# A change to a kernel

A Trainium2 kernel in raw Bass. Each change is traced through the code before it is run; then its result is given, and at the end why.

## The inputs

From the reference program:

~~~python
kernel_name = 'mk_gnn_resnorm_d1_gnn_r8_8d9e11'
_drawn_inputs = setup_inputs
def setup_inputs(seed: int=0):
    np.random.seed(seed)
    _w = jnp.asarray
    def _rec_inputs():
        import jax
        import jax.numpy as jnp
        _gk = jax.random.key(seed)
        x = -0.000202 + 1 * jax.random.normal(jax.random.fold_in(_gk, 1), (6250, 256), jnp.float32)
        src = jax.random.randint(jax.random.fold_in(_gk, 2), (200000,), 0, 6250, jnp.int32)
        dst = jax.random.randint(jax.random.fold_in(_gk, 3), (200000,), 0, 6250, jnp.int32)
        _o = jnp.argsort(dst, stable=True)
        src = src[_o]
        dst = dst[_o]
        return (x, src, dst)
    x, src, dst = _rec_inputs()
    def _L0_gnn_setup():
        import jax, jax.numpy as jnp
        import numpy as np
        N_NODES = 3125
        N_EDGES = 50000
        D = 256
        key = jax.random.key(seed)
        k1, k2, k3, k4, k5 = jax.random.split(key, 5)
        feat = jax.random.normal(k1, (N_NODES, D), dtype=jnp.float32)
        src = jax.random.randint(k2, (N_EDGES,), 0, N_NODES, dtype=jnp.int32)
        dst = jax.random.randint(k3, (N_EDGES,), 0, N_NODES, dtype=jnp.int32)
        a = float(np.sqrt(6.0 / (D + D)))
        W1 = jax.random.uniform(k4, (D, D), minval=-a, maxval=a, dtype=jnp.float32)
        W2 = jax.random.uniform(k5, (D, D), minval=-a, maxval=a, dtype=jnp.float32)
        b = jnp.zeros((D,), dtype=jnp.float32)
        return {'feat': feat, 'W1': W1, 'W2': W2, 'b': b, 'src': src, 'dst': dst}
    _L0_gnn_all = _L0_gnn_setup()
    _L0_gnn_in = {k: v for k, v in _L0_gnn_all.items() if k in ('W1', 'W2', 'b')}
    del _L0_gnn_all
    return {'x': x, 'src': src, 'dst': dst, 'L0_gnn_W1': _L0_gnn_in['W1'], 'L0_gnn_W2': _L0_gnn_in['W2'], 'L0_gnn_b': _L0_gnn_in['b']}
def setup_inputs(seed=0):
    import zlib
    import numpy as np
    out = dict(_drawn_inputs(seed))
    spreads = {'L0_gnn_b': (0.0, 0.8)}
    factors = {'L0_gnn_W2': 5.306}
    for name, (base, spread) in spreads.items():
        noise = np.random.default_rng([zlib.crc32(name.encode()), seed]).standard_normal(out[name].shape)
        drawn = base * np.exp(spread * noise) if base else spread * noise
        out[name] = jnp.asarray(drawn.astype(out[name].dtype))
    for name, factor in factors.items():
        out[name] = (out[name] * factor).astype(out[name].dtype)
    return out
~~~

## The kernel

This version passes the check below. Parts that the changes do not touch are left out, as marked.

~~~python
from contextlib import ExitStack
import concourse.bass as bass
from concourse import mybir
F32 = mybir.dt.float32
F32R = mybir.dt.float32r
BF16 = mybir.dt.bfloat16
I32 = mybir.dt.int32
F16 = mybir.dt.float16
ALU = mybir.AluOpType
ACT = mybir.ActivationFunctionType
AX_X = mybir.AxisListType.X
P = 128
TILES = 8
UNIT = 2
RING = 7
QUARTERS = 4
W = 48
NEAR = 3
LAG = 2
GATHER_BLOCKS = 16
FIRST_SLOT = 17
SLOTS_A_GROUP = (79, 10)
LIST_N = 2
LISTS_W = 4
LIST_STEP = 32
# ... lines 26 to 41 stand in the diff
HOT_RING = 3
PAIR_RING = 4
SPAN = 7
BATCH = 4
SLOTS = 8
def build(nc, x, src, dst, w1, w2, bias, src_t, dst_t, starts, spans, out):
    N, D = x.shape
    E = src.shape[0]
    H = D // P
    BLOCKS = -(-N // P)
    BG = GATHER_BLOCKS
    BD = BLOCKS - BG
    ROWS_LAST = N - (BLOCKS - 1) * P
    HIST_GROUPS = -(-E // (P * HT))
    GROUPS = BG * QUARTERS + 1
    TT = HIST_GROUPS * HT
    GT = -(-(GROUPS + 1) // QUARTERS) * QUARTERS * TILES
    WN = LISTS_W * LIST_N
    WT = LISTS_W
    WB = P // WN
    HT2 = HOT_WINDOWS * WT
    BATCHES = BD * WB // HOT_WINDOWS
    LISTS_B = WB * WT
    SETS = -(-BLOCKS * LISTS_B // P)
    GSETS = BG * LISTS_B // P
    DSETS = SETS - GSETS
    ND0 = BG * P
    LKEYS = LIST_N * BLOCKS
    KEYS = LISTS_W * LKEYS
    TAB = DSETS * P
# ... lines 72 to 81 left out
    with ctx:
        def sb(name, shape, dt):
            return ctx.enter_context(nc.sbuf_tensor(name, shape, dt))
        def sem(name):
# ... lines 86 to 91 stand in the diff
        iota_bps = iota_w[:, P // 2:P].bitcast(BF16)
        w1_sb = sb("w1_sb", [P, H, D], F32)
        w2_sb = sb("w2_sb", [P, H, D], F32)
        bias_sb = sb("bias_sb", [P, D], F32)
# ... lines 96 to 106 stand in the diff
        s_basep = sem("s_basep"); s_setup = sem("s_setup"); s_bcast = sem("s_bcast")
        s_widx = sem("s_widx"); s_wrow = [sem(f"s_wrow{i}") for i in range(SETS)]; s_wkey = sem("s_wkey"); s_lowbits = sem("s_lowbits"); s_lowf = sem("s_lowf")
        s_wtr = sem("s_wtr"); s_wtc = sem("s_wtc"); s_hot1 = sem("s_hot1")
# ... lines 110 to 112 left out
        s_ya = sem("s_ya"); s_p0 = sem("s_p0"); s_r = sem("s_r"); s_p1 = sem("s_p1"); s_p2 = sem("s_p2")
        s_high = sem("s_high")
# ... lines 115 to 121 stand in the diff
            return tables.enter_context(nc.sbuf_tensor(name, shape, dt))
        words = sbt("words", [P, SETS * 2 * P], I32)
        wbits = sbt("wbits", [P, 2, DSETS, P], I32)
# ... lines 125 to 132 left out
        in_set = sbt("in_set", [P, ROW_CHUNKS, SETS], BF16)
        before_set = sbt("before_set", [P, ROW_CHUNKS, SETS], BF16)
        tables.close()
# ... lines 136 to 145 stand in the diff
                return ph1.enter_context(nc.sbuf_tensor(name, shape, dt))
# ... lines 147 to 157 stand in the diff
            held_i = sb1("held_i", [1, GT // TILES], I32)
            held = sb1("held", [1, GT // TILES], F32)
            near = sb1("near", [1, GT // TILES], F32)
            in_reach = sb1("in_reach", [1, GROUPS], F32)
            widx = sb1("widx", [P, SETS], I32)
            hist = ExitStack()
            def sbh(name, shape, dt):
# ... lines 165 to 171 stand in the diff
            iota_i = sbh("iota_i", [P, P], I32)
            start_i = sbh("start_i", [P, P], I32)
            start_h = sbh("start_h", [P, P], F16)
# ... lines 175 to 180 stand in the diff
            lo_step = sbh("lo_step", [P, 2, HT, P], BF16)
            hi_hot1 = sbh("hi_hot1", [P, HI_RING, HT, HI_COLS], BF16)
# ... lines 183 to 186 left out
            def ps1(name, shape):
                return ph1.enter_context(nc.psum_tensor(name, shape, F32))
            base_ps = ps1("base_ps", [P, 512])
# ... lines 190 to 196 stand in the diff
            stepped = sorted(signed + pooled)
            list_batches = ([(k, s, min(4, SETS - s)) for s in range(GSETS, SETS, 4) for k in range(2)]
                            + [(0, s, min(4, GSETS - s)) for s in range(0, GSETS, 4)])
# ... lines 200 to 202 left out
            with nc.Block() as block:
                @block.sync
                def _(sp):
                    sp.dma_start(starts_i[:, :], starts[:, :]).then_inc(s_starts, 16)
                    sp.dma_start(src_i[:, :], src_t[:, :]).then_inc(s_src, 16)
                    sp.dma_start(dst_f[:, :], dst_t[:, 0:GT]).then_inc(s_dst, 16)
                    sp.dma_start(xs[:, 0:BLOCKS - 1, :],
                                 x[0:(BLOCKS - 1) * P, :].rearrange("(c p) d -> p c d", p=P)).then_inc(s_x, 16)
                    sp.wait_ge(s_pad, 1)
                    sp.dma_start(xs[0:ROWS_LAST, BLOCKS - 1, :], x[(BLOCKS - 1) * P:N, :]).then_inc(s_x, 16)
# ... lines 213 to 222 left out
                def _(pool):
# ... lines 224 to 226 left out
                    nc.gpsimd.iota(held_i[0:1, :], pattern=[[P, GT // TILES // QUARTERS], [0, QUARTERS]], base=-LAG * P,
                                   channel_multiplier=0)
# ... lines 229 to 232 left out
                    nc.gpsimd.memset(xs[:, BLOCKS - 1, :], 0.0)
# ... lines 234 to 239 stand in the diff
                    pool.wait_ge(s_widx, 1)
                    nc.gpsimd.nop(nofuse=True)
                    for s in range(SETS):
                        nc.gpsimd.indirect_dma_start(
                            out=words[:, s * 2 * P:(s + 1) * 2 * P], out_offset=None, in_=spans[:, :],
# ... lines 245 to 250 stand in the diff
                        pool.wait_ge(s_differ, at + 1)
                    pool.wait_ge(s_iotab, 1)
                    for i, g in enumerate(pooled):
                        pool.wait_ge(s_pairs1, 2 * (sum(g * HT >= t1 for _, t1 in PAIR_PARTS) + 1))
# ... lines 255 to 263 left out
                def _(dve):
                    n = [0]
                    def link(ins):
                        n[0] += 1
                        ins.then_inc(s_setup, 1)
                        dve.wait_ge(s_setup, n[0])
# ... lines 270 to 281 left out
                    for c0, c1 in BELOW_PARTS:
                        nc.vector.tensor_tensor(starts_below[:, c0:c1, :],
                                                start_h[:, :].unsqueeze(1).to_broadcast([P, c1 - c0, P]),
                                                row_h[:, 1, c0:c1].unsqueeze(2).to_broadcast([P, c1 - c0, P]),
                                                ALU.is_gt).then_inc(s_below, 1)
                    dve.wait_ge(s_src, 16)
                    for t0, t1 in PAIR_PARTS:
                        nc.vector.tensor_single_scalar(bits[:, 0, t0:t1], src_i[:, t0:t1], P - 1, ALU.bitwise_and)
                        nc.vector.tensor_single_scalar(bits[:, 1, t0:t1], src_i[:, t0:t1], 7,
                                                       ALU.arith_shift_right).then_inc(s_bits, 1)
                    nc.vector.tensor_scalar(iota_half[:, :], iota_i[:, :], 0.5, None, ALU.add)
                    nc.vector.tensor_copy(iota_b[:, :], iota_i[:, :]).then_inc(s_iotab, 1)
                    dve.wait_ge(s_iotab, 1)
# ... lines 295 to 301 stand in the diff
                                            ).then_inc(s_widx, 1)
                    def factor_hots(g):
                        part = sum(g * HT >= t1 for _, t1 in PAIR_PARTS)
                        dve.wait_ge(s_pairs1, 2 * (part + 1))
                        at = slice(g * HT, (g + 1) * HT)
# ... lines 307 to 323 left out
                    def gather_tables():
# ... lines 325 to 329 left out
                        for k in range(2):
                            nc.vector.tensor_tensor(rel[:, :, k].rearrange("p (g t) -> p g t", t=TILES),
                                                    dst_f[:, :].rearrange("p (g t) -> p g t", t=TILES),
                                                    base_ps[:, 0:GT // TILES].unsqueeze(2)
                                                    .to_broadcast([P, GT // TILES, TILES]), ALU.subtract)
# ... lines 335 to 386 stand in the diff
                    link(nc.vector.reciprocal(rs[:, :], rtmp[:, :]))
                    link(nc.vector.tensor_tensor(rtmp[:, :], rs[:, :], rs[:, :], ALU.mult))
# ... lines 389 to 391 left out
                    nc.vector.tensor_tensor(rs[:, :], rs[:, :], rtmp[:, :], ALU.mult).then_inc(s_rs, 1)
# ... lines 393 to 400 stand in the diff
                        dve.wait_ge(s_high, c + 1)
                        nc.vector.tensor_tensor(yp[:, b0:b1, D:HALVES * D], xs[:, b0:b1, :],
                                                yp[:, b0:b1, 0:D].bitcast(F32), ALU.subtract)
                    def remainder(c):
# ... lines 405 to 408 left out
                        nc.vector.tensor_tensor(rest[:, c % 2, 0:b1 - b0, :], xs[:, b0:b1, :],
                                                stage[:, c % STAGE, 0:b1 - b0, 0:D], ALU.subtract).then_inc(s_r, 1)
                    def last_part(c):
                        b0, b1 = X_CHUNKS[c]
# ... lines 413 to 440 stand in the diff
                        act.wait_ge(s_bits, i + 1)
# ... lines 442 to 449 left out
                    def steps(i):
# ... lines 451 to 456 left out
                        else:
# ... lines 458 to 460 left out
                            for t in range(HT):
                                last = nc.scalar.activation(lo_step[:, k % 2, t, :], iota_b[:, :], ACT.Sign,
                                                            bias=half_lo[:, g * HT + t:g * HT + t + 1])
                        last.then_inc(s_step, 1)
                    def list_table(b):
                        k, s, m = list_batches[b]
                        act.wait_ge(s_wtr, b + 1)
                        into = tab[:, k, (s - GSETS) * P:(s - GSETS + m) * P] if s >= GSETS else tab_g[:, s * P:(s + m) * P]
                        nc.scalar.copy(into, wt_ps[:, b % 2, 0:m * P]).then_inc(s_wtc, 1)
                    for i in range(len(stepped)):
                        if i == kept_by[0] - 1:
                            act.wait_ge(s_lowbits, 1)
                            nc.scalar.copy(wkey[:, GSETS:, 0, :], wbits[:, 0, :, :]).then_inc(s_lowf, 1)
                        for b in range(len(list_batches)):
# ... lines 475 to 480 stand in the diff
                    nc.scalar.activation(rtmp[:, :], deg[:, :], ACT.Sqrt).then_inc(s_sqrt, 1)
# ... lines 482 to 507 left out
                def _(pe):
# ... lines 509 to 523 left out
                    def histogram(g):
                        pe.wait_ge(s_hot1, g + 1)
                        if g in stepped:
                            pe.wait_ge(s_step, stepped.index(g) + 1)
                            into, low = step_ps, (lo_hotp[:, pooled.index(g) % G_RING, :, :] if g in pooled
                                                  else lo_step[:, signed.index(g) % 2, :, :])
                        else:
                            into, low = hist_ps, lo_hot1[:, plain.index(g) % 2, :, :]
# ... lines 532 to 534 left out
                        last.then_inc(s_hist, 1)
# ... lines 536 to 549 stand in the diff
                            turn_lists(turn_at[g])
# ... lines 551 to 553 left out
                    pe.wait_ge(s_stepsum, 1)
# ... lines 555 to 569 stand in the diff
                return ph2.enter_context(nc.sbuf_tensor(name, shape, dt))
# ... lines 571 to 586 stand in the diff
            stats = sb2("stats", [P, 2, 6], F32)
            mv = sb2("mv", [P, 2, 2], F32)
# ... lines 589 to 598 left out
            emb_ps = ps2("emb_ps", [P, 512])
# ... lines 600 to 612 left out
            s_g0 = sem("s_g0")
# ... lines 614 to 619 stand in the diff
            CW = H * W
            UNITS = TILES // UNIT
            SPLIT = [BLOCKS * i // WB for i in range(WB + 1)]
            DENSE = 1
# ... lines 624 to 627 left out
            ACC_AFTER = 3
# ... lines 629 to 635 left out
            def gathered_from(b):
                at = group_slot(last_group(b + LAG)) + ACC_AFTER
# ... lines 638 to 652 left out
            ends = sorted([((d + 2) * WB, DENSE, d) for d in range(BD)] + [(gathered_from(b), 0, b) for b in range(BG)])
# ... lines 654 to 656 left out
            end_of = {(k, b): n for n, (_, k, b) in enumerate(ends)}
            def ends_due(u, after):
                return [end_at[u - after]] if u - after in end_at else []
# ... lines 660 to 665 stand in the diff
                @block.sync
                def _(sp):
                    def load(n):
                        at, m = node_block(n) * P, rows_in(n)
                        sp.dma_start(xb[0:m, n % 2, :], x[at:at + m, :]).then_inc(s_xb[n % 2], 16)
                    load(0)
                    load(1)
                    for n in range(len(ends)):
                        at, m = node_block(n) * P, rows_in(n)
                        sp.wait_ge(s_o, n + 1)
                        sp.dma_start(out[at:at + m, :], emb[0:m, n % 2, :]).then_inc(s_out[n % 2], 16)
                        if n + 2 < len(ends):
                            load(n + 2)
                    for k in range(2):
                        sp.wait_ge(s_out[k], 16 * len(range(k, len(ends), 2)))
                @block.gpsimd
                def _(pool):
# ... lines 683 to 700 left out
                def _(act):
# ... lines 702 to 718 left out
                    def block_sums(b):
                        j = b + LAG
                        act.wait_ge(s_near, j)
                        if b >= 1:
                            act.wait_ge(s_g0, b)
                        nc.scalar.copy(gb[:, :, :], gT[:, (j % 2) * H:(j % 2) * H + H, 0:P]).then_inc(s_gb, 1)
                    def low_sums(n):
                        _, _, b = ends[n]
                        at = node_block(n)
# ... lines 728 to 730 left out
                        nc.scalar.activation(low_sum[:, :], g_ps[:, b % 2, D:HALVES * D], ACT.Copy,
                                             scale=rs[:, at:at + 1]).then_inc(s_lowsum, 1)
                    def copy_uvT(n):
                        act.wait_ge(s_uvT, n + 1)
                        if n >= 1:
                            act.wait_ge(s_prod, n)
                        nc.scalar.copy(uvT[:, :, :], uvT_ps[:, :].rearrange("p (h n) -> p h n", n=P)
                                       ).then_inc(s_uvc, 1)
# ... lines 739 to 745 stand in the diff
                    def row_std(n):
# ... lines 747 to 770 left out
                def _(pe):
# ... lines 772 to 815 left out
                    def turn_sums(b):
                        pe.wait_ge(s_gb, b + 1)
                        if b >= 1:
                            pe.wait_ge(s_uv, end_of[0, b - 1] + 1)
                        pe.wait_ge(s_acc, sum(slot <= gathered_at[b] for slot in slots))
                        for h in range(H):
                            last = nc.tensor.transpose(grp_ps[:, GAT + h * P:GAT + (h + 1) * P], gb[:, h, :], ident[:, :])
                        last.then_inc(s_g0, 1)
# ... lines 824 to 832 left out
                    def weights(n):
# ... lines 834 to 839 stand in the diff
                                                        start=(i == 0 and h == 0), stop=(i == 1 and h == H - 1))
                        last.then_inc(s_prod, 1)
# ... lines 842 to 857 left out
                def _(dve):
# ... lines 859 to 867 left out
                    def accumulate(g):
# ... lines 869 to 871 left out
                        base = nc.vector.value_load(base_i[0:1, g:g + 1], min_val=0, max_val=NEAR * P)
# ... lines 873 to 877 left out
                        at = gT[:, (j % 2) * H:(j % 2) * H + H, bass.ds(base, W)]
                        nc.vector.tensor_tensor(at, at, grp_ps[:, 0:CW].rearrange("p (h w) -> p h w", h=H),
                                                ALU.add).then_inc(s_acc, 1)
# ... lines 881 to 888 left out
                    def place_hots(Q, k):
                        dve.wait_ge(s_pairs, Q + 1)
# ... lines 891 to 897 stand in the diff
                        if k == 1:
                            last.then_inc(s_lo, 1)
                    links = [0]
                    def link(ins):
                        links[0] += 1
                        ins.then_inc(s_v, 1)
                        dve.wait_ge(s_v, links[0])
                    def sums(n):
                        _, k, b = ends[n]
                        e, at = n % 2, node_block(n)
                        if k == DENSE:
                            dve.wait_ge(s_lowsum, b + 1)
                        else:
                            dve.wait_ge(s_g0, b + 1)
                        dve.wait_ge(s_xb[e], (n // 2 + 1) * 16)
                        if n >= 1:
                            dve.wait_ge(s_uvT, n)
                        if k == DENSE:
                            nc.vector.scalar_tensor_tensor(out=uv[:, 1, :], in0=g_ps[:, b % 2, 0:D],
                                                           scalar=rs[:, at:at + 1], in1=low_sum[:, :],
                                                           op0=ALU.mult, op1=ALU.add).then_inc(s_whole, 1)
                            dve.wait_ge(s_whole, b + 1)
                            nc.vector.tensor_tensor(uv[:, 0, :], uv[:, 1, :], xb[:, e, :], ALU.add)
                            nc.vector.tensor_tensor(uv[:, 1, :], uv[:, 1, :], xb[:, e, :], ALU.mult).then_inc(s_uv, 1)
                        else:
                            g_in = grp_ps[:, GAT:GAT + D]
                            nc.vector.scalar_tensor_tensor(out=uv[:, 0, :], in0=g_in, scalar=rs[:, at:at + 1],
# ... lines 925 to 933 stand in the diff
                                                            in1=bias_sb[:, :], op0=ALU.mult, op1=ALU.add))
                        nc.vector.scalar_tensor_tensor(out=emb[:, e, :], in0=emb[:, e, :], scalar=0.01,
                                                       in1=emb[:, e, :], op0=ALU.mult, op1=ALU.max).then_inc(s_emb, 1)
                    def residual(n):
# ... lines 938 to 946 left out
                        nc.vector.tensor_scalar(veps[:, e:e + 1], mv[:, e, 1:2], 1e-5, None, ALU.add).then_inc(s_var, 1)
                    def layer_norm(n):
# ... lines 949 to 951 left out
                        nc.vector.tensor_scalar(emb[:, e, :], emb[:, e, :], mv[:, e, 0:1], rstd[:, e:e + 1],
                                                ALU.subtract, ALU.mult).then_inc(s_o, 1)
# ... lines 954 to 956 left out
                    for u in range(ALL):
# ... lines 958 to 962 left out
                        if u in hot_at:
# ... lines 964 to 969 stand in the diff
                            if g % QUARTERS == 0:
# ... lines 971 to 981 left out
        with ph3:
# ... lines 983 to 1044 left out
            with nc.Block() as block:
# ... lines 1046 to 1150 left out
                def _(dve):
                    with when_general(nc.vector):
# ... lines 1153 to 1159 left out
                        def link(ins, n, at):
                            ins.then_inc(q_v, 1)
                            dve.wait_ge(q_v, n * LINKS3 + at)
# ... lines 1163 to 1202 left out
                        nc.vector.sem_inc(q_emb, 1)
# ... lines 1204 to 1210 left out
def kernel(**inputs):
# ... lines 1212 to 1221 left out
    edges = {k: _np.asarray(inputs[k]) for k in ('src', 'dst')}
    E = edges['src'].shape[0]
    rows = -(-E // LIST_STEP)
# ... lines 1225 to 1231 stand in the diff
                    ('dst_t', padded['dst'].reshape(tiles, P).T.astype(_np.float32)),
                    ('starts', starts), ('spans', spans)):
# ... lines 1234 to 1241 left out
~~~

## The check

Each version is built for the chip and then run in the instruction-level simulator with its race detector on. The run must end, and the outputs must be finite and agree with the reference within bounds. A version can fail by a data race, a semaphore race, a deadlock, NaN or inf, wrong values, a read of memory that it has not written, or a refusal by the build. The simulator fills memory that was never written with NaN and refuses most reads of bytes that still belong to an earlier tile. The race detector takes semaphore waits and drains, with what follows from them, as order. Queue order serves between TensorE's matmuls and transposes, except in the row-tile case below; on another engine it does not order a compute instruction's write after an earlier compute instruction's read, whatever the distance. It also counts as data races, when nothing orders them, two engines on one PSUM bank and 32-partition quadrant, reads included; two matmuls from different row tiles of one tiling mode into one bank and quadrant; and two Pool instructions in which different Q7 cores both read or both write the same 16 partitions, the cores being counted from each operand's start partition. A wait on an engine's compute instruction covers its earlier compute instructions. Most reads of SBUF or PSUM bytes last written under another tensor's name are refused, padding included.

## Change 1, to the kernel above

~~~diff
--- before.py
+++ after.py
@@ -26,16 +26,16 @@
 PAD_ID = 8191
 PARTS = 3
 HALVES = 2
-X_CHUNKS = ((0, 4), (4, 11), (11, 18), (18, 25), (25, 32), (32, 39), (39, 45), (45, 49))
+X_CHUNKS = ((0, 2), (2, 8), (8, 14), (14, 20), (20, 26), (26, 32), (32, 38), (38, 44), (44, 49))
 STAGE = 3
 HT = 16
 HI_COLS = 50
 HI_RING = 6
 G_RING = 3
 FIRST_TURNS = 'VVVSVVVSVVS' * 2
-LATER_TURNS = 'VGVSVGVVGVSGVVGV'
+LATER_TURNS = 'VGVGVVGVSVGVGVGV'
 TABLES_AT = 8
-KEYS_AT = 16
+KEYS_AT = 22
 TURN_STEP = 2
 LAST_SOONER = 3
 HOT_WINDOWS = 2
@@ -86,6 +86,8 @@
             return ctx.enter_context(nc.semaphore(name))
         ident = sb("ident", [P, P], F32)
         ones_b = sb("ones_b", [P, 1], BF16)
+        minus_b = sb("minus_b", [P, 1], BF16)
+        ones_f = sb("ones_f", [P, 1], F32)
         numbers = ExitStack()
         iota_w = numbers.enter_context(nc.psum_tensor("iota_w", [P, 512], F32))
         iota_ps = iota_w[:, 0:P // 2].bitcast(F16)
@@ -96,11 +98,15 @@
         idx_tab = sb("idx_tab", [P, GT], I32)
         rel = sb("rel", [P, GT, 2], F16)
         base_i = sb("base_i", [1, GT // TILES], I32)
-        tab = sb("tab", [P, 2, TAB], F16)
+        tab = sb("tab", [P, 2, TAB], BF16)
+        tab_g = sb("tab_g", [P, GSETS * P], BF16)
+        steps_at = sb("steps_at", [P, 2, LIST_N], BF16)
         rs = sb("rs", [P, BLOCKS], F32)
         has = sb("has", [P, BLOCKS], F32)
         general = sb("general", [1, 1], I32)
         reached = sb("reached", [1, 1], F32)
+        met = sb("met", [P, 2], F32)
+        degrees = sb("degrees", [P, BLOCKS], F32)
         s_iota = sem("s_iota"); s_pad = sem("s_pad"); s_const = sem("s_const"); s_w = sem("s_w")
         s_starts = sem("s_starts"); s_src = sem("s_src"); s_dst = sem("s_dst")
         s_x = sem("s_x")
@@ -115,7 +121,7 @@
         s_differ = sem("s_differ"); s_bits = sem("s_bits"); s_pairs1 = sem("s_pairs1"); s_half = sem("s_half")
         s_step = sem("s_step"); s_steps = sem("s_steps"); s_stepsum = sem("s_stepsum")
         s_below = sem("s_below")
-        s_mask = sem("s_mask"); s_masks = sem("s_masks"); s_indeg = sem("s_indeg"); s_insum = sem("s_insum"); s_inall = sem("s_inall"); s_flag = sem("s_flag")
+        s_limits = sem("s_limits"); s_tables = sem("s_tables"); s_square = sem("s_square"); s_met = sem("s_met")
         s_ystore = [sem(f"s_ystore{i}") for i in range(STAGE)]
         tables = ExitStack()
         def sbt(name, shape, dt):
@@ -136,10 +142,6 @@
         yp = sb("yp", [P, BLOCKS, HALVES * D], F32R)
         wedge = words[:, :].rearrange("p (s k e) -> p s k e", k=2, s=SETS)
         wkey = words[:, :].bitcast(F32).rearrange("p (s k e) -> p s k e", k=2, s=SETS)
-        MASKS = LIST_N * SETS * P // 2
-        masks = words[:, 0:MASKS].bitcast(BF16).rearrange("p (l i) -> p l i", i=LIST_N)
-        mine, met = (words[:, MASKS + i * GT:MASKS + i * GT + GROUPS * TILES].bitcast(F32) for i in range(2))
-        assert MASKS + 2 * GT <= SETS * 2 * P
         ph1 = ExitStack()
         with ph1:
             def sb1(name, shape, dt):
@@ -147,11 +149,9 @@
             xs = sb1("xs", [P, BLOCKS, D], F32)
             deg = sb1("deg", [P, BLOCKS], F32)
             rtmp = sb1("rtmp", [P, BLOCKS], F32)
-            degrees = sb1("degrees", [P, BLOCKS], F32)
-            met_sum = sb1("met_sum", [P, 1], F32)
-            in_sums = sb1("in_sums", [P, 2], F32)
-            in_edges = sb1("in_edges", [P, 1], F32)
-            ones_f = sb1("ones_f", [P, 1], F32)
+            limits = sb1("limits", [P, 3], F32)
+            offset = sb1("offset", [P, GROUPS * TILES], F32)
+            side = sb1("side", [P, GROUPS * TILES], BF16)
             ones = sb1("ones", [1, P], F32)
             thr_i = sb1("thr_i", [P, SETS], I32)
             thr = sb1("thr", [P, SETS], F32)
@@ -165,7 +165,6 @@
                 return hist.enter_context(nc.sbuf_tensor(name, shape, dt))
             dst_f = sbh("dst_f", [P, GT], F32)
             starts_i = sbh("starts_i", [P, ROW_CHUNKS], I32)
-            tab_g = sbh("tab_g", [P, GSETS * P], F16)
             iota_b = sbh("iota_b", [P, P], BF16)
             iota_h = sbh("iota_h", [P, P], F16)
             iota_half = sbh("iota_half", [P, P], BF16)
@@ -175,6 +174,7 @@
             ones_w = sbh("ones_w", [P, P], BF16)
             zeros_b = sbh("zeros_b", [P, P], BF16)
             differ = sbh("differ", [P, P], F32)
+            ident_b = sbh("ident_b", [P, P], F32)
             step_sums = sbh("step_sums", [P, BLOCKS], F32)
             lo_hot1 = sbh("lo_hot1", [P, 2, HT, P], BF16)
             lo_hotp = sbh("lo_hotp", [P, G_RING, HT, P], BF16)
@@ -190,7 +190,6 @@
             hist_ps = ps1("hist_ps", [P, 512])
             below_ps = ps1("below_ps", [P, 512])
             step_ps = ps1("step_ps", [P, 512])
-            in_ps = ps1("in_ps", [P, 512])
             wt_ps = ps1("wt_ps", [P, 2, 512])
             turns = (FIRST_TURNS + LATER_TURNS * HIST_GROUPS)[:HIST_GROUPS]
             signed, pooled, plain = ([g for g in range(HIST_GROUPS) if turns[g] == of] for of in 'SGV')
@@ -234,6 +233,8 @@
                     nc.gpsimd.memset(ident[:, :], 0.0)
                     nc.gpsimd.memset(ones_b[:, :], 1.0)
                     nc.gpsimd.memset(ones_f[:, :], 1.0)
+                    nc.gpsimd.memset(minus_b[:, :], -1.0)
+                    nc.gpsimd.memset(ident_b[:, :], 0.0)
                     nc.gpsimd.memset(differ[:, :], 0.0)
                     nc.gpsimd.drain().then_inc(s_pad, 1)
                     pool.wait_ge(s_pad, 1)
@@ -245,6 +246,15 @@
                             in_offset=bass.IndirectOffsetOnAxis(ap=widx[:, s:s + 1], axis=0)).then_inc(s_wrow[s], 16)
                     nc.gpsimd.affine_select(out=ident[:, :], in_=ident[:, :], compare_op=ALU.not_equal, fill=1.0,
                                             base=0, pattern=[[-1, P]], channel_multiplier=1).then_inc(s_const, 1)
+                    nc.gpsimd.affine_select(out=ident_b[:, :], in_=ident_b[:, :], compare_op=ALU.not_equal,
+                                            fill=float(BLOCKS), base=0, pattern=[[-1, P]], channel_multiplier=1
+                                            ).then_inc(s_const, 1)
+                    for i in range(2):
+                        for k in range(LIST_N):
+                            nc.gpsimd.memset(steps_at[:, i, k:k + 1], float((i + k) * BLOCKS))
+                    for i, limit in enumerate((-(W - 1) / 2, (W / 2) ** 2, ND0 - 0.5)):
+                        last = nc.gpsimd.memset(limits[:, i:i + 1], limit)
+                    last.then_inc(s_limits, 1)
                     for at, (base, fill) in enumerate(((0, 0.5), (1, -0.5), (-(P - 1), 0.5))):
                         nc.gpsimd.affine_select(out=differ[:, :], in_=differ[:, :], compare_op=ALU.not_equal, fill=fill,
                                                 base=base, pattern=[[-1, P]], channel_multiplier=1).then_inc(s_differ, 1)
@@ -295,7 +305,7 @@
                     nc.vector.tensor_copy(iota_w[:, 0:P // 2], iota_h[:, :].bitcast(F32))
                     nc.vector.tensor_copy(iota_w[:, P // 2:P], iota_b[:, :].bitcast(F32)).then_inc(s_iotap, 1)
                     dve.wait_ge(s_iotap, 1)
-                    nc.vector.tensor_copy(thr[:, :], thr_i[:, :])
+                    nc.vector.tensor_scalar(thr[:, :], thr_i[:, :], -1.0, None, ALU.mult)
                     link(nc.vector.tensor_copy(held[0:1, :], held_i[0:1, :]))
                     dve.wait_ge(s_bcast, 1)
                     nc.vector.tensor_scalar(widx[:, :], below_ps[:, 0:SETS], -1.0, 0.0, ALU.add, ALU.max
@@ -335,52 +345,23 @@
                         link(nc.vector.tensor_scalar(in_reach[:, :], near[0:1, 0:GROUPS], float(P), float(NEAR * P),
                                                      ALU.max, ALU.min))
                         link(nc.vector.tensor_tensor(in_reach[:, :], in_reach[:, :], near[0:1, 0:GROUPS], ALU.is_equal))
-                        link(nc.vector.reduce_sum(reached[0:1, :], in_reach[:, :], axis=AX_X))
+                        nc.vector.reduce_sum(reached[0:1, :], in_reach[:, :], axis=AX_X).then_inc(s_tables, 1)
                     def list_keys():
                         for i in range(SETS):
                             dve.wait_ge(s_wrow[i], 16)
                         nc.vector.tensor_single_scalar(wbits[:, 0, :, :], wedge[:, GSETS:, 0, :], P - 1, ALU.bitwise_and)
-                        nc.vector.tensor_single_scalar(wbits[:, 1, :, :], wedge[:, GSETS:, 0, :], 7, ALU.arith_shift_right)
-                        link(nc.vector.tensor_tensor(wkey[:, :, 1, :], wedge[:, :, 1, :],
-                                                     thr[:, :].unsqueeze(2).to_broadcast([P, SETS, P]), ALU.subtract))
+                        link(nc.vector.tensor_single_scalar(wbits[:, 1, :, :], wedge[:, GSETS:, 0, :], 7,
+                                                            ALU.arith_shift_right))
                         nc.vector.sem_inc(s_lowbits, 1)
-                        link(nc.vector.tensor_scalar(wkey[:, :, 1, :], wkey[:, :, 1, :], -1.0, float(LIST_N),
-                                                     ALU.max, ALU.min))
                         nc.vector.scalar_tensor_tensor(out=wkey[:, GSETS:, 1, :], in0=wkey[:, GSETS:, 1, :],
                                                        scalar=float(BLOCKS), in1=wbits[:, 1, :, :],
                                                        op0=ALU.mult, op1=ALU.add).then_inc(s_wkey, 1)
-                    def list_masks():
-                        dve.wait_ge(s_wtc, len(list_batches))
-                        for at, keys, step in ((slice(0, GSETS * P), tab_g[:, :], 1.0),
-                                               (slice(GSETS * P, SETS * P), tab[:, 0, :], float(BLOCKS))):
-                            nc.vector.tensor_single_scalar(masks[:, at, 1], keys, step, ALU.is_ge).then_inc(s_mask, 1)
-                        for i, (at, keys, step) in enumerate(((slice(0, GSETS * P), tab_g[:, :], 1.0),
-                                                              (slice(GSETS * P, SETS * P), tab[:, 0, :], float(BLOCKS)))):
-                            dve.wait_ge(s_mask, i + 1)
-                            nc.vector.scalar_tensor_tensor(out=masks[:, at, 0], in0=keys, scalar=0.0, in1=masks[:, at, 1],
-                                                           op0=ALU.is_ge, op1=ALU.subtract).then_inc(s_mask, 1)
-                        for i, (at, keys, step) in enumerate(((slice(0, GSETS * P), tab_g[:, :], 1.0),
-                                                              (slice(GSETS * P, SETS * P), tab[:, 0, :], float(BLOCKS)))):
-                            dve.wait_ge(s_mask, i + 3)
-                            last = nc.vector.scalar_tensor_tensor(out=masks[:, at, 1], in0=keys, scalar=LIST_N * step,
-                                                                  in1=masks[:, at, 1], op0=ALU.is_lt, op1=ALU.mult)
-                        last.then_inc(s_masks, 1)
-                    def edges_met():
-                        dve.wait_ge(s_masks, 1)
-                        link(nc.vector.tensor_single_scalar(mine[:, :], dst_f[:, 0:GROUPS * TILES], float(ND0), ALU.is_lt))
-                        link(nc.vector.scalar_tensor_tensor(out=met[:, :], in0=rel[:, 0:GROUPS * TILES, 0], scalar=0.0,
-                                                            in1=mine[:, :], op0=ALU.is_ge, op1=ALU.mult))
-                        link(nc.vector.scalar_tensor_tensor(out=mine[:, :], in0=rel[:, 0:GROUPS * TILES, 0],
-                                                            scalar=float(W), in1=met[:, :], op0=ALU.is_lt, op1=ALU.mult))
-                        link(nc.vector.reduce_sum(met_sum[:, :], mine[:, :], axis=AX_X))
                     for g in range(HIST_GROUPS):
                         if g == TABLES_AT:
                             gather_tables()
                         if g == KEYS_AT:
                             list_keys()
                         factor_hots(g)
-                    list_masks()
-                    edges_met()
                     dve.wait_ge(s_histall, 1)
                     nc.vector.tensor_scalar(deg[:, :], hist_ps[:, 0:BLOCKS], 1.0, None, ALU.max).then_inc(s_deg, 1)
                     dve.wait_ge(s_sqrt, 1)
@@ -393,8 +374,6 @@
                     dve.wait_ge(s_rs, 1)
                     def high_half(c):
                         b0, b1 = X_CHUNKS[c]
-                        if c == 0:
-                            dve.wait_ge(s_indeg, 1)
                         nc.vector.tensor_copy(yp[:, b0:b1, 0:D], xs[:, b0:b1, :]).then_inc(s_high, 1)
                     def low_half(c):
                         b0, b1 = X_CHUNKS[c]
@@ -413,28 +392,13 @@
                         dve.wait_ge(s_p1, c + 1)
                         nc.vector.tensor_tensor(stage[:, c % STAGE, 0:b1 - b0, 2 * D:3 * D], rest[:, c % 2, 0:b1 - b0, :],
                                                 stage[:, c % STAGE, 0:b1 - b0, D:2 * D], ALU.subtract).then_inc(s_p2, 1)
-                    def in_degrees():
-                        dve.wait_ge(s_indeg, 1)
-                        nc.vector.tensor_copy(degrees[:, :], in_ps[:, 0:BLOCKS])
-                        link(nc.vector.tensor_scalar(has[:, :], in_ps[:, 0:BLOCKS], 0.0, None, ALU.is_gt))
-                        nc.vector.reduce_sum(in_sums[:, 0:1], degrees[:, :], axis=AX_X)
-                        link(nc.vector.reduce_sum(in_sums[:, 1:2], degrees[:, BG:], axis=AX_X))
-                        link(nc.vector.tensor_tensor(in_sums[:, 0:1], in_sums[:, 0:1], in_sums[:, 1:2], ALU.add))
-                        nc.vector.tensor_tensor(in_edges[:, :], in_sums[:, 0:1], met_sum[:, :], ALU.add).then_inc(s_insum, 1)
-                    def flag():
-                        dve.wait_ge(s_inall, 1)
-                        nc.vector.tensor_scalar(general[0:1, :], in_ps[0:1, P:P + 1], reached[0:1, 0:1],
-                                                float(2 * E + GROUPS), ALU.add, ALU.not_equal).then_inc(s_flag, 1)
                     for c in range(CHUNKS):
                         remainder(c)
                         high_half(c)
                         if c >= 1:
                             last_part(c - 1)
                         low_half(c)
-                        if c == 4:
-                            in_degrees()
                     last_part(CHUNKS - 1)
-                    flag()
                 @block.scalar
                 def _(act):
                     for i, (t0, t1) in enumerate(PAIR_PARTS):
@@ -475,6 +439,16 @@
                             if kept_by[b] == i:
                                 list_table(b)
                         steps(i)
+                    act.wait_ge(s_tables, 1)
+                    act.wait_ge(s_limits, 1)
+                    nc.scalar.activation(offset[:, :], rel[:, 0:GROUPS * TILES, 0], ACT.Square, bias=limits[:, 0:1]
+                                         ).then_inc(s_square, 1)
+                    nc.scalar.activation(side[:, :], dst_f[:, 0:GROUPS * TILES], ACT.Sign, scale=-1.0,
+                                         bias=limits[:, 2:3], accum_out=met[:, 0:1]).then_inc(s_met, 1)
+                    act.wait_ge(s_square, 1)
+                    act.wait_ge(s_met, 1)
+                    nc.scalar.activation(side[:, :], offset[:, :], ACT.Sign, scale=-1.0, bias=limits[:, 1:2],
+                                         accum_out=met[:, 1:2]).then_inc(s_met, 1)
                     act.wait_ge(s_steps, 1)
                     nc.scalar.copy(step_sums[:, :], step_ps[:, 0:BLOCKS]).then_inc(s_stepsum, 1)
                     act.wait_ge(s_deg, 1)
@@ -536,14 +510,20 @@
                     def turn_lists(b):
                         k, s, m = list_batches[b]
                         if b == 0:
-                            pe.wait_ge(s_const, 1)
+                            pe.wait_ge(s_const, 2)
                             pe.wait_ge(s_wkey, 1)
                             pe.wait_ge(s_lowf, 1)
                         if b >= 2:
                             pe.wait_ge(s_wtc, b - 1)
                         for i in range(m):
-                            last = nc.tensor.transpose(wt_ps[:, b % 2, i * P:(i + 1) * P],
-                                                       wkey[:, s + i, 1 - k, :], ident[:, :])
+                            into = wt_ps[:, b % 2, i * P:(i + 1) * P]
+                            if k == 1:
+                                last = nc.tensor.transpose(into, wkey[:, s + i, 0, :], ident[:, :])
+                            else:
+                                nc.tensor.matmul(into, wkey[:, s + i, 1, :], ident[:, :] if s >= GSETS else ident_b[:, :],
+                                                 start=True, stop=False)
+                                last = nc.tensor.matmul(into, thr[:, s + i:s + i + 1].to_broadcast([P, P]), ident_b[:, :],
+                                                        start=False, stop=True)
                         last.then_inc(s_wtr, 1)
                     for g in range(HIST_GROUPS):
                         if g in turn_at:
@@ -555,15 +535,6 @@
                     pe.wait_ge(s_differ, 3)
                     nc.tensor.matmul(hist_ps[:, 0:BLOCKS], differ[:, :], step_sums[:, :],
                                      start=False, stop=True).then_inc(s_histall, 1)
-                    pe.wait_ge(s_masks, 1)
-                    for b in range(BLOCKS):
-                        last = nc.tensor.matmul(in_ps[:, b:b + 1],
-                                                masks[:, b * LISTS_B:(b + 1) * LISTS_B, :].rearrange("p l i -> p (l i)"),
-                                                ones_b[:, :], start=True, stop=True)
-                    last.then_inc(s_indeg, 1)
-                    pe.wait_ge(s_insum, 1)
-                    nc.tensor.matmul(in_ps[0:1, P:P + 1], in_edges[:, :], ones_f[:, :],
-                                     start=True, stop=True).then_inc(s_inall, 1)
         ph2 = ExitStack()
         with ph2:
             def sb2(name, shape, dt):
@@ -571,16 +542,19 @@
             def ps2(name, shape, dt=F32):
                 return ph2.enter_context(nc.psum_tensor(name, shape, dt))
             hot = sb2("hot", [P, 2, TILES, W], BF16)
-            pairs = sb2("pairs", [P, PAIR_RING, 2, HT2, 2], F16)
-            lo_hot = sb2("lo_hot", [P, HOT_RING, HT2, P], F16)
-            key_hot = sb2("key_hot", [P, HOT_RING, HT2, LKEYS], F16)
+            pairs = sb2("pairs", [P, PAIR_RING, 2, HT2, 2], BF16)
+            lo_hot = sb2("lo_hot", [P, HOT_RING, HT2, P], BF16)
+            key_hot = sb2("key_hot", [P, HOT_RING, HT2, LKEYS], BF16)
+            masks = sb2("masks", [P, 2, 2, LISTS_B, LIST_N], BF16)
+            tally = sb2("tally", [P, 3], F32)
+            edges = sb2("edges", [P, 1], F32)
             gb = sb2("gb", [P, H, P], F32)
             xb = sb2("xb", [P, 2, D], F32)
             low_sum = sb2("low_sum", [P, D], F32)
             uv = sb2("uv", [P, 2, D], F32)
             uvT = sb2("uvT", [P, 2 * H, P], F32)
             emb = sb2("emb", [P, 2, D], F32)
-            squares = sb2("squares", [P, D], BF16)
+            squares = gb[:, 0, :].bitcast(BF16)
             ss = sb2("ss", [P, 2], F32)
             nrm = sb2("nrm", [P, 2], F32)
             inv = sb2("inv", [P, 2], F32)
@@ -614,6 +588,7 @@
             s_uv = sem("s_uv"); s_uvT = sem("s_uvT"); s_uvc = sem("s_uvc"); s_prod = sem("s_prod")
             s_emb = sem("s_emb"); s_sq = sem("s_sq"); s_norm = sem("s_norm"); s_v = sem("s_v")
             s_var = sem("s_var"); s_std = sem("s_std"); s_o = sem("s_o")
+            s_mask = sem("s_mask"); s_tally = sem("s_tally"); s_flag = sem("s_flag")
             s_xb = [sem("s_xb0"), sem("s_xb1")]
             s_out = [sem("s_out0"), sem("s_out1")]
             GAT = 192
@@ -660,6 +635,11 @@
             def node_block(n):
                 _, k, b = ends[n]
                 return b + BG if k == DENSE else b
+            couples = sorted((end_of[k, b], k, tuple(range(b, min(b + 2, count))))
+                             for k, count in ((0, BG), (DENSE, BD)) for b in range(0, count, 2))
+            assert all(at >= i for i, (at, _, _) in enumerate(couples))
+            TALLY = len(couples)
+            FLAG = TALLY + 1
             def rows_in(n):
                 return ROWS_LAST if node_block(n) == BLOCKS - 1 else P
             with nc.Block() as block:
@@ -739,7 +719,10 @@
                     def row_norm(n):
                         e = n % 2
                         act.wait_ge(s_emb, n + 1)
-                        nc.scalar.activation(squares[:, :], emb[:, e, :], ACT.Square, accum_out=ss[:, e:e + 1]
+                        read = sum(ends[end_of[0, b]][0] <= ends[n][0] + 10 for b in range(BG))
+                        if read:
+                            act.wait_ge(s_g0, read)
+                        nc.scalar.activation(squares, emb[:, e, :], ACT.Square, accum_out=ss[:, e:e + 1]
                                              ).then_inc(s_sq, 1)
                         act.wait_ge(s_sq, n + 1)
                         nc.scalar.activation(nrm[:, e:e + 1], ss[:, e:e + 1], ACT.Sqrt).then_inc(s_norm, 1)
@@ -834,6 +817,16 @@
                         pe.wait_ge(s_uvc, n + 1)
                         if n >= 1:
                             pe.wait_ge(s_emb, n)
+                        if n < TALLY:
+                            pe.wait_ge(s_mask, n + 1)
+                            for j, _ in enumerate(couples[n][2]):
+                                for i, sign in enumerate((ones_b, minus_b)):
+                                    nc.tensor.matmul(emb_ps[:, D + j:D + j + 1],
+                                                     masks[:, j, i, :, :].rearrange("p l k -> p (l k)"), sign[:, :],
+                                                     start=(i == 0), stop=(i == 1))
+                        if n == FLAG:
+                            pe.wait_ge(s_tally, 1)
+                            nc.tensor.matmul(emb_ps[0:1, D:D + 1], edges[:, :], ones_f[:, :], start=True, stop=True)
                         for i, w in enumerate((w1_sb, w2_sb)):
                             for h in range(H):
                                 last = nc.tensor.matmul(emb_ps[:, 0:D], uvT[:, i * H + h, :], w[:, h, :],
@@ -891,7 +884,7 @@
                         cols, hots = ((LKEYS, key_hot), (P, lo_hot))[k]
                         last = nc.vector.tensor_tensor(
                             hots[:, Q % HOT_RING, :, :].rearrange("p t (c two) -> p t c two", two=2),
-                            iota_ps[:, 0:cols].rearrange("p (c two) -> p c two", two=2).unsqueeze(1)
+                            iota_bps[:, 0:cols].rearrange("p (c two) -> p c two", two=2).unsqueeze(1)
                             .to_broadcast([P, HT2, cols // 2, 2]),
                             pairs[:, Q % PAIR_RING, k, :, :].unsqueeze(2).to_broadcast([P, HT2, cols // 2, 2]),
                             ALU.is_equal)
@@ -925,9 +918,38 @@
                                                            in1=xb[:, e, :], op0=ALU.mult, op1=ALU.add)
                             nc.vector.scalar_tensor_tensor(out=uv[:, 1, :], in0=g_in, scalar=rs[:, at:at + 1],
                                                            in1=xb[:, e, :], op0=ALU.mult, op1=ALU.mult).then_inc(s_uv, 1)
+                    def list_masks(n):
+                        if n >= 1:
+                            dve.wait_ge(s_prod, n)
+                        _, k, blocks = couples[n]
+                        keys = tab[:, 0, :] if k == DENSE else tab_g
+                        for j, b in enumerate(blocks):
+                            last = nc.vector.tensor_tensor(
+                                masks[:, j, :, :, :],
+                                keys[:, b * LISTS_B:(b + 1) * LISTS_B].unsqueeze(1).unsqueeze(3)
+                                .to_broadcast([P, 2, LISTS_B, LIST_N]),
+                                steps_at[:, :, :].unsqueeze(2).to_broadcast([P, 2, LISTS_B, LIST_N]), ALU.is_ge)
+                        last.then_inc(s_mask, 1)
+                    def in_degrees(n):
+                        if n < TALLY:
+                            _, k, blocks = couples[n]
+                            at = slice(blocks[0] + BG, blocks[-1] + BG + 1) if k == DENSE else slice(blocks[0], blocks[-1] + 1)
+                            nc.vector.tensor_copy(degrees[:, at], emb_ps[:, D:D + len(blocks)])
+                            link(nc.vector.tensor_scalar(has[:, at], emb_ps[:, D:D + len(blocks)], 0.0, None, ALU.is_gt))
+                        if n == TALLY:
+                            nc.vector.reduce_sum(tally[:, 0:1], degrees[:, :], axis=AX_X)
+                            nc.vector.reduce_sum(tally[:, 1:2], degrees[:, BG:], axis=AX_X)
+                            link(nc.vector.tensor_tensor(tally[:, 2:3], met[:, 0:1], met[:, 1:2], ALU.add))
+                            link(nc.vector.scalar_tensor_tensor(out=tally[:, 2:3], in0=tally[:, 2:3], scalar=0.5,
+                                                                in1=tally[:, 0:1], op0=ALU.mult, op1=ALU.add))
+                            nc.vector.tensor_tensor(edges[:, :], tally[:, 2:3], tally[:, 1:2], ALU.add).then_inc(s_tally, 1)
+                        if n == FLAG:
+                            nc.vector.tensor_scalar(general[0:1, :], emb_ps[0:1, D:D + 1], reached[0:1, 0:1],
+                                                    float(2 * E + GROUPS), ALU.add, ALU.not_equal).then_inc(s_flag, 1)
                     def embed(n):
                         e, at = n % 2, node_block(n)
                         dve.wait_ge(s_prod, n + 1)
+                        in_degrees(n)
                         if n >= 2:
                             dve.wait_ge(s_out[e], n // 2 * 16)
                         link(nc.vector.scalar_tensor_tensor(out=emb[:, e, :], in0=emb_ps[:, 0:D], scalar=has[:, at:at + 1],
@@ -964,6 +986,8 @@
                             one_hots(hot_at[u])
                         for n in ends_due(u, SUMS_AFTER):
                             sums(n)
+                            if n < TALLY:
+                                list_masks(n)
                         if u in acc_at:
                             accumulate(acc_at[u])
                             g = acc_at[u] + 1
@@ -1225,7 +1249,8 @@
     tiles = -(-E // (P * HT)) * HT
     padded = {k: _np.pad(v, (0, tiles * P - E), constant_values=PAD_ID) for k, v in edges.items()}
     cols = -(-rows // P)
-    spans = _np.stack([_np.lib.stride_tricks.sliding_window_view(padded[k], P)[:rows * LIST_STEP:LIST_STEP]
+    words = {'src': padded['src'], 'dst': padded['dst'].astype(_np.float32).view(_np.int32)}
+    spans = _np.stack([_np.lib.stride_tricks.sliding_window_view(words[k], P)[:rows * LIST_STEP:LIST_STEP]
                        for k in ('src', 'dst')], axis=1).reshape(rows, 2 * P)
     starts = _np.pad(edges['dst'][::LIST_STEP], (0, cols * P - rows), constant_values=PAD_ID).reshape(P, cols)
     for name, a in (('src_t', padded['src'].reshape(tiles, P).T),
~~~

### Trace

1. Hunks in order.
   - Constants: `X_CHUNKS` becomes nine chunks, and `LATER_TURNS` and `KEYS_AT=22` change.
   - Persistent buffers: `minus_b`, `ones_f`, `tab_g`, `steps_at`, `met`, `degrees`; `tab` becomes BF16.
   - Semaphores: `s_limits`, `s_tables`, `s_square`, `s_met` replace the mask and in-degree ones.
   - The `masks`, `mine`, `met` views of `words` go.
   - Phase 1 gains `limits`, `offset`, `side`, `ident_b` and loses PSUM `in_ps`.
   - Pool fills the new constants, and `s_const` reaches 2.
   - DVE: `thr` is negated, clamps go, `list_masks`/`edges_met`/`in_degrees`/`flag` leave phase 1.
   - ACT: one Square and two Signs with `accum_out`.
   - PE: list keys come from two matmuls.
   - Phase 2: BF16 hots, `masks`, `tally`, `edges`, `squares` inside `gb`, couples of blocks, counts in `emb_ps` columns 256 and 257.
   - Host: `dst` words in `spans` become float bits.

2. Sizes: BLOCKS=49, BG=16, BD=33, WB=16, LISTS_B=64, SETS=25, GSETS=8, DSETS=17, TAB=2176. Chunks run 0, 2, 8, 14, 20, 26, 32, 38, 44, 49 with no gap, widest 6 instead of 7. The total space cannot be formed from the printed lines. Phase 2 gains 1024 bytes of `masks` and small columns, and drops 512 of `squares`; `tab_g` adds 2048 persistent bytes.

3. Is the key still right? The host writes `astype(_np.float32).view(_np.int32)`, and `wkey` is the F32 view of `words`, so no conversion is due. For s>=8, DVE makes 49*dst+high in place, at most 8191*49+63, exact in fp32. PE computes `wkey.T @ ident`, then adds `thr.T @ ident_b`: out[e,n] = wkey[n,e] + 49*(-thr[n]). For s<8 the first product uses `ident_b`, giving 49*(dst-thr). Both have the orientation of the old transpose. The pair is start=True then start=False on the same columns with nothing between, so the bank's cleared bits do no harm to finished neighbours.

4. Does BF16 break the missing clamp? Valid keys are 0 to 97, exact in BF16. A dst below thr gives at most -49+48=-1, and 98 or more stays at least 98 after rounding. BF16 does not overflow at 400000. `iota_bps` holds 0 to 127, so key and low-bit comparisons stay exact. Closed.

5. A matmul multiplies every row by zeros, so a NaN in `wkey` would spread. `for i in range(SETS): dve.wait_ge(s_wrow[i], 16)` precedes `s_wkey`, which PE awaits, so all rows have landed. `thr` precedes that on DVE. `ident_b` is memset, drained, selected to 49 on its diagonal and counted in `s_const`; PE waits for 2. In the dense sets slot 0 is awaited by `s_lowf`. Closed.

6. Do `wbits` and the in-place write race? `link` after the shift waits for both bit operations, then `sem_inc(s_lowbits, 1)`. ACT writes slot 0 while DVE writes slot 1: disjoint bytes.

7. ACT sums. `rel` and `dst_f` are ready through `s_tables`, incremented on DVE at g=8 after `rel`; `s_limits` covers all three `limits` memsets. `offset` = (rel-23.5)^2 against 576 is positive for rel 0..47 and negative at 48 (600.25). The other Sign is positive for dst<2048. The second Sign overwrites `side` only after `s_met` 1. No later writer of the hist region meets these reads, as they precede `s_stepsum`, hence `s_histall`.

8. Is 0.5*(m0+m1) the old count? It is both minus neither, so an entry with dst>=2048 out of its window would subtract one. 65*8*128=66560 entries are covered against about 65536 with dst<2048. The rest lie in the last groups. 1024 sorted edges span about 32 nodes, against a window of 48, so those are +1-1=0. The sum is then the gathered edges, and the total is 2E. Half of the sum is an integer, since each Sign sum over 520 columns is even. The base formula is partly left out, but the old test used the same `rel`.

9. Phase 1 order. `high_half` loses its wait on `s_indeg`, whose purpose was the masks in `words` under `yp`. Those masks are gone, and the remaining PE reads of `words` come before `s_histall`, on which DVE waits before `deg`. Turns: six S in the first 22, five later; rings are indexed by `signed`, `pooled`, `plain`. `turn_at` and `kept_by` are computed in left-out lines. DVE reaches g=22 once groups around 17 are consumed, needing only stepped groups 3, 7, 10, 14. No cycle appears in the printed lines.

10. `list_masks(n)`: out [P,2,64,2], keys broadcast over i and k, `steps_at` 0,49 / 49,98 over lists. Three free dims, as in `place_hots`. Ones times (>=0, >=49) minus (>=49, >=98) gives the two bins. Columns (l k) make 128 outputs. For the last dense couple only block 32 is used: keys 2048..2111 of 2176.

11. Coverage: 8+17=25 couples, TALLY=25, FLAG=26, ends 49. Couples are sorted by distinct end indices, so the i-th has at>=i and the assert holds. At n=0 the counts arrive with `s_prod` 1, `has` is linked, then `embed(0)` reads it. At n=24 the last `degrees` are linked; at n=25 the reduces read them; at n=26 PE waits `s_tally`. Each step of `tally` is linked before its reader.

12. `emb_ps`: PE writes columns 256, 257 after `pe.wait_ge(s_emb, n)`, covering DVE's reads of n-1. The following start=True clears bits, not data, by the Trainium skill's PSUM page. DVE reads after `s_prod` n+1. `masks` are overwritten only after `s_prod` n. Could that wait deadlock? At n=1 it needs `weights(0)`, which needs only `uvT(0)` and `masks(0)`, both already issued. At n=12 it needs `weights(11)`, which needs `embed(10)`; DVE must have issued it before `sums(12)`. The unit lags are left out, so that rests on spacing of ends.

13. `squares` in `gb`: 128 fp32 hold 256 BF16 exactly. Its write must follow PE's transposes of `gb`: `act.wait_ge(s_g0, read)`, with `read` counting gathered ends within 10 units. Too few would race with PE; too many would make ACT wait on a `block_sums` it has not issued. ACT's unit schedule is left out, so the margin 10 cannot be confirmed. The reverse direction closes: `act.wait_ge(s_sq, n + 1)` orders `squares` before the next copy into `gb`.

14. The flag: `edges` [P,1] against `ones_f` gives one fp32 at partition 0; 400000+65 is exact. `general` is written at n=26, before the third phase.

15. Weighing: the arithmetic, coverage and the printed semaphores hold. The riskiest new access is `squares` over `gb`, closed by the `s_g0` wait if its count of 10 suits the unseen schedule; next is the wait in `list_masks`. Neither shows a fault in the printed lines. The forecast is a pass.

Verdict before the run: it passes the check (chance of passing: 79 in 100).

### Result

The version passed the check. It also gave the right result on a Trainium2 chip.

## Why change 1 passed

A near version failed with a data race:

~~~text
RaceCondition: Single-core race (core 0)
WRITE(words) without proper synchronization with prior op READ(words) which is DVE instruction #68, but this WRITE is only synchronized with DVE instructions through #67.
Prior Instruction I-442 : DVE TensorScalarPtr out=[dt.int32@wbits_set+2176:[[4352, 128], [1, 2176]]] in=[dt.int32@words_set+2048:[[6400, 128], [256, 17], [1, 128]], 7] op0=AluOpType.arith_shift_right reverse0=False op1=AluOpType.bypass reverse1=False apply_transpose=False is_tensor_scalar_addr=False is_scalar_tensor_tensor=False is_tensor_tensor_scan=False negate_second_output=False  update:S[s_setup]++1
[cut]
~~~

From that version to this one:

~~~diff
--- before.py
+++ after.py
@@ -350,8 +350,8 @@
                         for i in range(SETS):
                             dve.wait_ge(s_wrow[i], 16)
-                        nc.vector.tensor_single_scalar(wbits[:, 0, :, :], wedge[:, GSETS:, 0, :], P - 1, ALU.bitwise_and
-                                                       ).then_inc(s_lowbits, 1)
+                        nc.vector.tensor_single_scalar(wbits[:, 0, :, :], wedge[:, GSETS:, 0, :], P - 1, ALU.bitwise_and)
                         link(nc.vector.tensor_single_scalar(wbits[:, 1, :, :], wedge[:, GSETS:, 0, :], 7,
                                                             ALU.arith_shift_right))
+                        nc.vector.sem_inc(s_lowbits, 1)
                         nc.vector.scalar_tensor_tensor(out=wkey[:, GSETS:, 1, :], in0=wkey[:, GSETS:, 1, :],
                                                        scalar=float(BLOCKS), in1=wbits[:, 1, :, :],
@@ -555,5 +555,5 @@
             uvT = sb2("uvT", [P, 2 * H, P], F32)
             emb = sb2("emb", [P, 2, D], F32)
-            squares = uv[:, 0, 0:D // 2].bitcast(BF16)
+            squares = gb[:, 0, :].bitcast(BF16)
             ss = sb2("ss", [P, 2], F32)
             nrm = sb2("nrm", [P, 2], F32)
@@ -720,4 +720,7 @@
                         e = n % 2
                         act.wait_ge(s_emb, n + 1)
+                        read = sum(ends[end_of[0, b]][0] <= ends[n][0] + 10 for b in range(BG))
+                        if read:
+                            act.wait_ge(s_g0, read)
                         nc.scalar.activation(squares, emb[:, e, :], ACT.Square, accum_out=ss[:, e:e + 1]
                                              ).then_inc(s_sq, 1)
@@ -903,5 +906,4 @@
                         if n >= 1:
                             dve.wait_ge(s_uvT, n)
-                            dve.wait_ge(s_sq, n)
                         if k == DENSE:
                             nc.vector.scalar_tensor_tensor(out=uv[:, 1, :], in0=g_ps[:, b % 2, 0:D],
~~~

The easiest place to break is `list_keys`. Both DVE bit operations read slot 0 of `words` (`wedge[:, GSETS:, 0, :]`). After `act.wait_ge(s_lowbits, 1)`, ACT overwrites that slot with `nc.scalar.copy(wkey[:, GSETS:, 0, :], wbits[:, 0, :, :])`. The version that passes puts `link(...)` around the shift, the second reader. DVE therefore waits for the shift, and for the mask operation before it, and only then runs `nc.vector.sem_inc(s_lowbits, 1)`.

The near version put `.then_inc(s_lowbits, 1)` on the mask operation. The message names the shift, I-442, as DVE #68, reading `words_set+2048` with 17 sets of 128 at step 256: slot 0 of the dense sets. The write was ordered only through #67, likely the mask operation. The writer is cut off; it is likely the ACT copy. A link on the shift alone does not help there, because ACT was already released.

The deciding rule comes from the check and the message: a wait on an engine's compute instruction covers that instruction and its earlier compute instructions, never a later reader. The kernel before the change was protected because a `link` on the later `wkey` subtraction preceded `sem_inc(s_lowbits, 1)`. A chip run of the near version was not run.

The trace in hindsight. Step 6 decided it: the link after the shift waits for both reads before ACT is released. Step 12 has a false detail: "weights(0), which needs only uvT(0) and masks(0)". The code also prints `pe.wait_ge(s_uvc, n + 1)`, so ACT's `copy_uvT(0)` is needed too; at n=0 that copy's own printed wait is only on `s_uvT`, which adds no cycle; its place in ACT's order is left out. Step 9 (`turn_at`, `kept_by`), step 12 (unit lags) and step 13 (the margin 10 on `s_g0`) rested on left-out lines, and step 8 on a partly hidden base. The pass settles that these bring no race, deadlock or wrong value under the check, and the chip gave the right result. Step 15 ranked `squares` above the `words` reuse that the near version broke.

To carry over. When an in-place buffer is handed to another engine by a semaphore, list every reader of the overwritten bytes and check that the increment is on the last of them, on a later compute instruction, or behind a wait or drain that covers them, not on the one that produced the consumer's input.
